# Node-table prologue reworked: GpSimd centring in place of full normalisation, the row scale applied when the tables leave PSUM, and the table_a stores moved to the SP queue

A Trainium2 kernel in raw Bass, reviewed for correctness before it was run.

## The reference

~~~python
import numpy as np
import jax
import jax.numpy as jnp
def _softmax(x, axis=-1):
    return jax.nn.softmax(x, axis=axis)
def _gelu(x):
    return jax.nn.gelu(x, approximate=True)
def _silu(x):
    return jax.nn.silu(x)
def _sigmoid(x):
    return jax.nn.sigmoid(x)
def _layernorm(x, axis=-1, eps=1e-05):
    m = jnp.mean(x, axis=axis, keepdims=True)
    v = jnp.var(x, axis=axis, keepdims=True)
    return (x - m) / jnp.sqrt(v + eps)
def _scatter_add(tgt, idx, src, axis=0):
    return tgt.at[idx].add(src)
def _segment_sum(src, seg, n):
    return jax.ops.segment_sum(src, seg, n)
kernel_name = 'mk_gnn_preln_d1_gnn_r8_d2d58e'
def setup_inputs(seed: int=0):
    np.random.seed(seed)
    _w = jnp.asarray
    def _rec_inputs():
        import jax
        import jax.numpy as jnp
        _gk = jax.random.key(seed)
        x = -0.000202 + 1 * jax.random.normal(jax.random.fold_in(_gk, 1), (12500, 128), jnp.float32)
        src = jax.random.randint(jax.random.fold_in(_gk, 2), (200000,), 0, 12500, jnp.int32)
        dst = jax.random.randint(jax.random.fold_in(_gk, 3), (200000,), 0, 12500, jnp.int32)
        _o = jnp.argsort(dst, stable=True)
        src = src[_o]
        dst = dst[_o]
        edge_attr_128 = 0.000133148 + 1.00009 * jax.random.normal(jax.random.fold_in(_gk, 12), (200000, 128), jnp.float32)
        return (x, src, dst, edge_attr_128)
    x, src, dst, edge_attr_128 = _rec_inputs()
    def _L0_gnn_setup():
        import jax, jax.numpy as jnp
        import numpy as np
        N_NODES = 6250
        N_EDGES = 100000
        H = 128
        LN_EPS = 1e-05
        def _layernorm(h, gamma, beta):
            mu = jnp.mean(h, axis=-1, keepdims=True)
            var = jnp.mean(jnp.square(h - mu), axis=-1, keepdims=True)
            return gamma * (h - mu) * jax.lax.rsqrt(var + LN_EPS) + beta
        key = jax.random.key(seed)
        ks = jax.random.split(key, 8)
        x = jax.random.normal(ks[0], (N_NODES, H), dtype=jnp.float32)
        senders = jax.random.randint(ks[1], (N_EDGES,), 0, N_NODES, dtype=jnp.int32)
        receivers = jax.random.randint(ks[2], (N_EDGES,), 0, N_NODES, dtype=jnp.int32)
        edge_feat = jax.random.normal(ks[3], (N_EDGES, H), dtype=jnp.float32)
        lim = 1.0 / np.sqrt(3 * H)
        W1 = jax.random.uniform(ks[4], (3 * H, H), minval=-lim, maxval=lim, dtype=jnp.float32)
        b1 = jax.random.uniform(ks[5], (H,), minval=-lim, maxval=lim, dtype=jnp.float32)
        ln_gamma = jnp.ones((H,), dtype=jnp.float32)
        ln_beta = jnp.zeros((H,), dtype=jnp.float32)
        return {'x': x, 'senders': senders, 'receivers': receivers, 'edge_feat': edge_feat, 'W1': W1, 'b1': b1, 'ln_gamma': ln_gamma, 'ln_beta': ln_beta}
    _L0_gnn_all = _L0_gnn_setup()
    _L0_gnn_in = {k: v for k, v in _L0_gnn_all.items() if k in ('W1', 'b1', 'ln_gamma', 'ln_beta')}
    del _L0_gnn_all
    return {'x': x, 'src': src, 'dst': dst, 'edge_attr_128': edge_attr_128, 'L0_gnn_W1': _L0_gnn_in['W1'], 'L0_gnn_b1': _L0_gnn_in['b1'], 'L0_gnn_ln_gamma': _L0_gnn_in['ln_gamma'], 'L0_gnn_ln_beta': _L0_gnn_in['ln_beta']}
def reference(x, src, dst, edge_attr_128, L0_gnn_W1, L0_gnn_b1, L0_gnn_ln_gamma, L0_gnn_ln_beta):
    import jax
    import jax.numpy as jnp
    def _L0_gnn_ref(x, senders, receivers, edge_feat, W1, b1, ln_gamma, ln_beta):
        import jax, jax.numpy as jnp
        import numpy as np
        N_NODES = 6250
        N_EDGES = 100000
        H = 128
        LN_EPS = 1e-05
        def _layernorm(h, gamma, beta):
            mu = jnp.mean(h, axis=-1, keepdims=True)
            var = jnp.mean(jnp.square(h - mu), axis=-1, keepdims=True)
            return gamma * (h - mu) * jax.lax.rsqrt(var + LN_EPS) + beta
        cat = jnp.concatenate((x[senders], x[receivers], edge_feat), axis=-1)
        msg = jax.nn.relu(cat @ W1 + b1)
        aggr = jax.ops.segment_sum(msg, receivers, num_segments=x.shape[0])
        h = aggr + x
        return _layernorm(h, ln_gamma, ln_beta)
    h = jnp.maximum(_layernorm(x, axis=-1), 0.0)
    x = x + _L0_gnn_ref(h, src, dst, edge_attr_128, L0_gnn_W1, L0_gnn_b1, L0_gnn_ln_gamma, L0_gnn_ln_beta)
    return x
_drawn_inputs = setup_inputs
def setup_inputs(seed=0):
    import zlib
    import numpy as np
    out = dict(_drawn_inputs(seed))
    spreads = {'L0_gnn_ln_gamma': (1.0, 0.2), 'L0_gnn_ln_beta': (0.0, 0.1)}
    factors = {}
    for name, (base, spread) in spreads.items():
        noise = np.random.default_rng([zlib.crc32(name.encode()), seed]).standard_normal(out[name].shape)
        drawn = base * np.exp(spread * noise) if base else spread * noise
        out[name] = jnp.asarray(drawn.astype(out[name].dtype))
    for name, factor in factors.items():
        out[name] = (out[name] * factor).astype(out[name].dtype)
    return out
~~~

## The kernel before

This version passed the check below.

Parts that the change does not touch are left out, as marked.

~~~python
from contextlib import ExitStack
import concourse.bass as bass
from concourse import mybir
F32 = mybir.dt.float32
I32 = mybir.dt.int32
ALU = mybir.AluOpType
ACT = mybir.ActivationFunctionType
AX = mybir.AxisListType
P = 128
H = 128
EPS = 1e-5
SUB = 4
GROUP = P * SUB
UNROLL = 4
WIN = 64
LEAD = 128
AHEAD = 5
WIDE = 512
CHUNK = 7
DVE_BLOCKS = 3
def past(value, n):
    return not isinstance(value, int) or value >= n
def build(nc, x, src, dst, edge_attr, w1, b1, gamma, beta, out):
    N, E = x.shape[0], edge_attr.shape[0]
    BLOCKS = -(-N // P)
    LAST_ROWS = N - (BLOCKS - 1) * P
    FULL_GROUPS = E // GROUP
    GROUPS = -(-E // GROUP)
    ROUNDS = -(-GROUPS // UNROLL)
    TAIL_START = E - GROUP
    TAIL_DONE = (FULL_GROUPS * GROUP - TAIL_START) // SUB
    QUADS = 4
    ROWS = -(-GROUPS // QUADS)
    ID_ROWS = QUADS * ROWS
    PER_GROUP = P // UNROLL
    CHUNKS = BLOCKS // CHUNK
    ALL_BLOCKS = ROUNDS - 1 + AHEAD
    WIDES = -(-(BLOCKS * P) // WIDE)
    ID_LOADS = 2 + ROWS - (FULL_GROUPS - (QUADS - 1) * ROWS)
    LEFT = GROUPS - (ROUNDS - 1) * UNROLL
# ... lines 41 to 44 left out
    table_a = nc.dram_tensor("table_a", (BLOCKS * P, H), F32)
    table_b = nc.dram_tensor("table_b", (ALL_BLOCKS * P, H), F32)
    ctx = ExitStack()
    with ctx:
        def sb(name, shape, dt=F32):
            return ctx.enter_context(nc.sbuf_tensor(name, shape, dt))
        def bank(name):
            return ctx.enter_context(nc.psum_tensor(name, [P, 512], F32))
        def sem(name):
            return ctx.enter_context(nc.semaphore(name))
# ... lines 55 to 59 left out
        base_i = sb("base_i", [1, ID_ROWS], I32)
        scale_all = sb("scale_all", [P, ALL_BLOCKS])
        shift_all = sb("shift_all", [P, ALL_BLOCKS])
        ident = sb("ident", [P, P])
        ones = sb("ones", [P, P])
        zeros = sb("zeros", [P, P])
        eps = sb("eps", [P, 1])
        count = sb("count", [P, WIDE])
        w_a = sb("w_a", [P, H])
        w_b = sb("w_b", [P, H])
        w_c = sb("w_c", [P, H])
        b1_all = sb("b1_all", [P, H])
        gamma_all = sb("gamma_all", [P, H])
        beta_all = sb("beta_all", [P, H])
        flag = sb("flag", [1, 1], I32)
        normal = sb("normal", [P, 2, CHUNK, H])
        h_cols = sb("h_cols", [P, 2, CHUNK, P])
        a_out = sb("a_out", [P, 2, CHUNK, H])
        b_first = sb("b_first", [P, AHEAD, H])
        halves = sb("halves", [P, CHUNK, 6])
        pair_sum = sb("pair_sum", [P, CHUNK, 2])
        pair_gap = sb("pair_gap", [P, CHUNK])
        gap_sq = sb("gap_sq", [P, CHUNK])
        four_var = sb("four_var", [P, CHUNK])
        deviation = sb("deviation", [P, CHUNK])
        ids_at = ALL_BLOCKS * P - 4 * QUADS * GROUP
        ids_i = aggr[:, ids_at:ids_at + 2 * QUADS * GROUP].bitcast(I32).rearrange(
# ... lines 87 to 119 left out
        ps_turn = [[ps_edge[0], ps_edge[1]], [ps_hot[0], ps_hot[1]]]
        ps_tab = [[ps_pre[0], ps_pre[1]], [ps_sum, ps_fin]]
        ps_ids = [[ps_pre[0], ps_pre[1], ps_sum, ps_fin], [ps_edge[0], ps_edge[1], ps_hot[0], ps_hot[1]]]
        s_weights = sem("s_weights")
        s_ids = [sem("s_ids_src"), sem("s_ids_dst")]
        s_x = [sem("s_x0"), sem("s_x1")]
        s_pad = sem("s_pad")
        s_const = sem("s_const")
        s_cast = [sem("s_cast_src"), sem("s_cast_dst")]
        s_range = sem("s_range")
        s_diag = sem("s_diag")
        s_ids_turned = sem("s_ids_turned")
        s_ids_kept = sem("s_ids_kept")
        s_plan = sem("s_plan")
        s_plan_kept = sem("s_plan_kept")
        s_planned = sem("s_planned")
        s_vec = sem("s_vec")
        s_var = sem("s_var")
        s_dev = sem("s_dev")
        s_norm = sem("s_norm")
        s_normal_dve = sem("s_normal_dve")
        s_normal_pool = sem("s_normal_pool")
        s_turned = sem("s_turned")
        s_h_cols = sem("s_h_cols")
        s_tab = sem("s_tab")
        s_a_kept = sem("s_a_kept")
        s_a_stored = [sem("s_a_stored0"), sem("s_a_stored1")]
        s_b_first = sem("s_b_first")
        s_b_first_kept = sem("s_b_first_kept")
        s_b_stored = sem("s_b_stored")
        s_zero = sem("s_zero")
        s_gate_pool = sem("s_gate_pool")
        s_gate_dve = sem("s_gate_dve")
        s_edges = [sem(f"s_edges{u}") for u in range(UNROLL)]
        s_b_win = [sem(f"s_b_win{u}") for u in range(UNROLL)]
# ... lines 155 to 194 left out
        block = ctx.enter_context(nc.Block())
        def node_rows(tensor, c):
            return tensor[bass.ds(c * (CHUNK * P), CHUNK * P), :].rearrange("(b p) f -> p b f", p=P)
        def group_rows(start):
            return edge_attr[bass.ds(start, GROUP), :].rearrange("(p k) f -> p (k f)", p=P)
        def start_of(i, u):
            if isinstance(i, int) and i * UNROLL + u >= FULL_GROUPS:
                return TAIL_START
            return i * (UNROLL * GROUP) + u * GROUP
        def x_block(b):
            return x_all[:, bass.ds(b, 1), :].rearrange("p o f -> p (o f)")
        def before(i, u):
# ... lines 207 to 210 left out
        def _(sp):
            def load_x(c, par):
                if not isinstance(c, int) or c < CHUNKS - 1:
                    sp.dma_start(x_all[:, bass.ds(c * CHUNK, CHUNK), :], node_rows(x, c)).then_inc(s_x[par], 16)
                else:
                    first = (CHUNKS - 1) * CHUNK
                    sp.dma_start(x_all[:, first:BLOCKS - 1, :],
                                 x[first * P:(BLOCKS - 1) * P, :].rearrange("(b p) f -> p b f", p=P)
                                 ).then_inc(s_x[par], 16)
                    sp.wait_ge(s_pad, 1)
                    sp.dma_start(x_all[0:LAST_ROWS, BLOCKS - 1, :], x[(BLOCKS - 1) * P:N, :]
                                 ).then_inc(s_x[par], 16)
            def load_ids(a, ids):
                full = FULL_GROUPS - (QUADS - 1) * ROWS
# ... lines 225 to 230 left out
                for r in range(full, ROWS):
                    sp.dma_start(ids_i[r:r + 1, a, QUADS - 1, :],
                                 ids[TAIL_START:E].rearrange("(r e) -> r e", r=1)).then_inc(s_ids[a], 16)
            load_x(0, 0)
            load_ids(1, dst)
            load_x(1, 1)
            load_ids(0, src)
            sp.dma_start(w_a[:, :], w1[0:H, :]).then_inc(s_weights, 16)
            sp.dma_start(w_b[:, :], w1[H:2 * H, :]).then_inc(s_weights, 16)
            sp.dma_start(w_c[:, :], w1[2 * H:3 * H, :]).then_inc(s_weights, 16)
            for tile, row in ((b1_all, b1), (gamma_all, gamma), (beta_all, beta)):
                sp.dma_start(tile[:, :], row.rearrange("(o f) -> o f", o=1).to_broadcast([P, H])
                             ).then_inc(s_weights, 16)
            with sp.Fori(1, CHUNKS // 2 - 1) as pair:
                for par in range(2):
                    sp.wait_ge(s_x[par], pair * 16)
                    load_x(pair * 2 + par, par)
            for par in range(2):
                sp.wait_ge(s_x[par], (CHUNKS // 2 - 1) * 16)
                load_x(CHUNKS - 2 + par, par)
            sp.wait_ge(s_planned, 3)
            crooked = sp.value_load(flag[0:1, 0:1], min_val=0, max_val=ID_ROWS)
            with sp.If(crooked < 1):
                def step(i, u):
                    g = i * UNROLL + u
                    if past(i, 1):
                        sp.wait_ge(s_edge_turned, g - UNROLL + 1)
                    sp.dma_start(edges[:, u, :], group_rows(start_of(i, u))).then_inc(s_edges[u], 16)
                    if past(i, 1):
                        sp.wait_ge(s_pre, g - UNROLL + 1)
                    if u == 0:
                        sp.wait_ge(s_b_stored, 16 if isinstance(i, int) and i < 2 else (i - 1) * 16)
                    base = sp.value_load(base_i[0:1, bass.ds(g, 1)], min_val=0, max_val=N - 1)
                    sp.dma_start(b_win[0:WIN, u, :], table_b[bass.ds(base, WIN), :]).then_inc(s_b_win[u], 16)
                sp.wait_ge(s_zero, 1)
                for i in range(3):
                    for u in range(UNROLL):
                        step(i, u)
                with sp.Fori(3, ROUNDS - 1) as i:
                    for u in range(UNROLL):
                        step(i, u)
                    sp.wait_ge(s_out, i - 2)
                    sp.dma_start(out[bass.ds((i - 3) * P, P), :], out_rows[:, :]).then_inc(s_out_stored, 16)
                for u in range(LEFT):
                    step(ROUNDS - 1, u)
# ... lines 276 to 281 left out
            with sp.Else():
                def load(g, start):
                    sp.wait_ge(g_turned, g)
                    sp.dma_start(edges[:, 0, :], group_rows(start)).then_inc(g_edges, 16)
                with sp.Fori(0, FULL_GROUPS) as g:
                    load(g, g * GROUP)
                load(FULL_GROUPS, TAIL_START)
                with sp.Fori(0, BLOCKS - 1) as b:
                    sp.wait_ge(s_out, b + 1)
                    sp.dma_start(out[bass.ds(b * P, P), :], out_rows[:, :]).then_inc(s_out_stored, 16)
                sp.wait_ge(s_out, BLOCKS)
                sp.dma_start(out[(BLOCKS - 1) * P:N, :], out_rows[0:LAST_ROWS, :]).then_inc(s_out_stored, 16)
                sp.wait_ge(s_out_stored, BLOCKS * 16)
        def normalise(eng, c, par, k):
            b = c * CHUNK + k
            return eng.tensor_scalar(normal[:, par, k, :], x_block(b), scale_all[:, bass.ds(b, 1)],
                                     shift_all[:, bass.ds(b, 1)], ALU.mult, ALU.add)
        @block.gpsimd
        def _(pool):
            pool.memset(ident[:, :], 0.0).then_inc(s_const, 1)
            pool.memset(ones[:, :], 1.0).then_inc(s_const, 1)
            pool.iota(even[:, :], pattern=[[ROWS * PER_GROUP, QUADS]], base=0, channel_multiplier=PER_GROUP,
                      allow_small_or_imprecise_dtypes=True).then_inc(s_const, 1)
            pool.memset(eps[:, :], EPS).then_inc(s_const, 1)
            pool.wait_ge(s_const, 4)
            pool.affine_select(out=ident[:, :], in_=ident[:, :], compare_op=ALU.not_equal, fill=1.0,
                               base=0, pattern=[[-1, P]], channel_multiplier=1).then_inc(s_const, 1)
            pool.memset(x_all[:, BLOCKS - 1:ALL_BLOCKS, :], 0.0).then_inc(s_pad, 1)
            pool.iota(count[:, :], pattern=[[1, WIDE]], base=0, channel_multiplier=0,
                      allow_small_or_imprecise_dtypes=True)
            pool.memset(scale_all[:, BLOCKS:ALL_BLOCKS], 0.0)
            pool.memset(shift_all[:, BLOCKS:ALL_BLOCKS], 0.0)
            pool.memset(zeros[:, :], 0.0)
            pool.memset(b_win[:, :, :], 0.0)
            pool.memset(onehot[:, :, :, :], 0.0).then_inc(s_zero, 1)
            def chunk(c, par):
                pool.wait_ge(s_norm, c + 1)
                if past(c, 2):
                    pool.wait_ge(s_turned, c - 1)
                for k in range(DVE_BLOCKS, CHUNK):
                    ins = normalise(pool, c, par, k)
                ins.then_inc(s_normal_pool, 1)
            chunk(0, 0)
            chunk(1, 1)
            with pool.Fori(1, CHUNKS // 2) as pair:
                for par in range(2):
                    chunk(pair * 2 + par, par)
            pool.wait_ge(s_planned, 3)
            crooked = pool.value_load(flag[0:1, 0:1], min_val=0, max_val=ID_ROWS)
            for par in range(2):
                pool.wait_ge(s_a_stored[par], (CHUNKS // 2) * 16)
            with pool.If(crooked < 1):
                def step(i, u):
# ... lines 335 to 338 left out
                    for k in range(SUB):
                        pool.indirect_dma_start(
                            a_rows[:, u, k, :], None, table_a[:, :],
                            bass.IndirectOffsetOnAxis(ap=picks[:, u, k:k + 1], axis=0),
                        ).then_inc(s_a_rows[u][k], 16)
# ... lines 344 to 350 left out
            with pool.Else():
                pool.wait_ge(s_b_stored, (BLOCKS - AHEAD + 1) * 16)
                with pool.Fori(0, GROUPS) as g:
                    pool.wait_ge(g_picks, (g + 1) * 2)
# ... lines 355 to 366 left out
        def _(pe):
            pe.wait_ge(s_const, 5)
            def turn_ids(a):
                pe.wait_ge(s_cast[a], 1)
                for q in range(QUADS):
                    for k in range(SUB):
                        mm = pe.transpose(ps_ids[a][q][:, k * ROWS:(k + 1) * ROWS],
                                          ids_f[0:ROWS, a, q, k::SUB], ident[0:ROWS, 0:ROWS])
                    mm.then_inc(s_ids_turned, 1)
            turn_ids(1)
# ... lines 377 to 379 left out
            for q in range(QUADS):
                pe.matmul(ps_sum[:, q * ROWS:(q + 1) * ROWS], ones[0:ROWS, :], diagonal[0:ROWS, q, 0:ROWS],
                          start=True, stop=True)
            for q in range(QUADS):
                mm = pe.matmul(ps_fin[0:1, 0:1], bad[0:ROWS, q:q + 1], ones[0:ROWS, 0:1],
                               start=(q == 0), stop=(q == QUADS - 1))
            mm.then_inc(s_plan, 1)
            pe.wait_ge(s_weights, 96)
            def turn_chunk(c, par):
                pe.wait_ge(s_normal_dve, c + 1)
                pe.wait_ge(s_normal_pool, c + 1)
                if past(c, 2):
                    pe.wait_ge(s_h_cols, c - 1)
                for k in range(CHUNK):
                    mm = pe.transpose(ps_turn[par][k // 4][:, (k % 4) * P:(k % 4 + 1) * P],
                                      normal[:, par, k, :], ident[:, :])
                mm.then_inc(s_turned, 1)
            def table_chunk(c, par):
                pe.wait_ge(s_h_cols, c + 1)
                if past(c, 2):
                    pe.wait_ge(s_a_kept, c - 1)
                for k in range(CHUNK):
                    mm = pe.matmul(ps_tab[par][k // 4][:, (k % 4) * H:(k % 4 + 1) * H],
                                   h_cols[:, par, k, :], w_a[:, :], start=True, stop=True)
                mm.then_inc(s_tab, 1)
            turn_chunk(0, 0)
            turn_chunk(1, 1)
            table_chunk(0, 0)
            pe.wait_ge(s_plan_kept, 1)
            for k in range(AHEAD):
                mm = pe.matmul(ps_tab[1][k // 4][:, (k % 4) * H:(k % 4 + 1) * H],
                               h_cols[:, 0, k, :], w_b[:, :], start=True, stop=True)
            mm.then_inc(s_b_first, 1)
            pe.wait_ge(s_b_first_kept, 1)
            with pe.Fori(1, CHUNKS // 2) as pair:
                for par in range(2):
                    turn_chunk(pair * 2 + par, par)
                    table_chunk(pair * 2 + par - 1, 1 - par)
            table_chunk(CHUNKS - 1, 1)
            pe.wait_ge(s_planned, 3)
            crooked = pe.value_load(flag[0:1, 0:1], min_val=0, max_val=ID_ROWS)
            pe.wait_ge(s_h_cols, CHUNKS)
            pe.wait_ge(s_a_kept, CHUNKS)
            def turn_total(b):
                pe.wait_ge(s_staged, b + 1)
                if past(b, 1):
                    pe.wait_ge(s_total, b)
                pe.transpose(ps_total, staged[:, :], ident[:, :]).then_inc(s_fin_turned, 1)
            def turn_hb(j):
                pe.wait_ge(s_hb, j + 1)
                if past(j, 1):
                    pe.wait_ge(s_b_kept, j)
                pe.transpose(ps_hb, hb_rows[:, :], ident[:, :]).then_inc(s_hb_turned, 1)
            def table_b_block(j):
                pe.wait_ge(s_hb_cols, j + 1)
# ... lines 435 to 502 left out
            with pe.Else():
# ... lines 504 to 507 left out
                with pe.Fori(0, GROUPS) as g:
# ... lines 509 to 518 left out
                    mm.then_inc(g_pre, 1)
                    with pe.Fori(0, WIDES) as w:
                        pe.wait_ge(g_msg, g + 1)
                        pe.wait_ge(g_hot, g * WIDES + w + 1)
# ... lines 523 to 526 left out
                        mm.then_inc(g_sum, 1)
                with pe.Fori(0, BLOCKS) as b:
                    turn_total(b)
        @block.scalar
        def _(act):
            act.wait_ge(s_const, 5)
            def deviate_chunk(c):
                act.wait_ge(s_var, c + 1)
                if past(c, 1):
                    act.wait_ge(s_norm, c)
                act.activation(deviation[:, :], four_var[:, :], ACT.Sqrt, bias=eps[:, 0:1], scale=0.25
                               ).then_inc(s_dev, 1)
            def h_columns(c, par):
                act.wait_ge(s_turned, c + 1)
                if past(c, 2):
                    act.wait_ge(s_tab, c - 1)
                act.activation(h_cols[:, par, 0:4, :].rearrange("p b n -> p (b n)"), ps_turn[par][0][:, :], ACT.Relu)
                act.activation(h_cols[:, par, 4:CHUNK, :].rearrange("p b n -> p (b n)"),
                               ps_turn[par][1][:, 0:(CHUNK - 4) * P], ACT.Relu).then_inc(s_h_cols, 1)
            def keep_a(c, par, half):
                act.wait_ge(s_tab, c + 1)
                if past(half, 1):
                    act.wait_ge(s_a_stored[par], half * 16)
                for m in range(2):
                    nb = min(4, CHUNK - 4 * m)
                    ins = act.activation(a_out[:, par, 4 * m:4 * m + nb, :].rearrange("p b f -> p (b f)"),
                                         ps_tab[par][m][:, 0:nb * H], ACT.Copy)
                ins.then_inc(s_a_kept, 1)
                act.wait_ge(s_a_kept, c + 1)
                act.dma_start(node_rows(table_a, c), a_out[:, par, :, :]).then_inc(s_a_stored[par], 16)
            deviate_chunk(0)
            for a, ids, at in ((1, dst_f, 0), (0, src_f, QUADS)):
                if a == 0:
                    act.wait_ge(s_ids[0], ID_LOADS * 16)
                    act.activation(ids_f[0:ROWS, 0, :, :], ids_i[0:ROWS, 0, :, :], ACT.Copy).then_inc(s_cast[0], 1)
                for q in range(QUADS):
                    act.wait_ge(s_ids_turned, at + q + 1)
                    act.activation(ids[:, q * ROWS:(q + 1) * ROWS, :].rearrange("p r k -> p k r"),
                                   ps_ids[a][q][:, 0:SUB * ROWS].rearrange("p (k r) -> p k r", k=SUB),
                                   ACT.Copy).then_inc(s_ids_kept, 1)
            deviate_chunk(1)
            h_columns(0, 0)
            deviate_chunk(2)
            h_columns(1, 1)
            keep_a(0, 0, 0)
            act.wait_ge(s_b_first_kept, 1)
            act.dma_start(table_b[0:AHEAD * P, :].rearrange("(b p) f -> p b f", p=P), b_first[:, :, :]
                          ).then_inc(s_b_stored, 16)
            with act.Fori(1, CHUNKS // 2 - 1) as pair:
                for par in range(2):
                    c = pair * 2 + par
                    deviate_chunk(c + 1)
                    h_columns(c, par)
                    keep_a(c - 1, 1 - par, pair - 1 + par)
            c = CHUNKS - 2
            deviate_chunk(c + 1)
            h_columns(c, 0)
            keep_a(c - 1, 1, CHUNKS // 2 - 2)
            h_columns(c + 1, 1)
            keep_a(c, 0, CHUNKS // 2 - 1)
            keep_a(c + 1, 1, CHUNKS // 2 - 1)
            act.wait_ge(s_planned, 3)
            crooked = act.value_load(flag[0:1, 0:1], min_val=0, max_val=ID_ROWS)
# ... lines 590 to 592 left out
            def stage(b):
                if past(b, 1):
                    act.wait_ge(s_fin_turned, b)
                    act.wait_ge(s_total, b)
                act.activation(staged[:, :], aggr[:, bass.ds(b * P, P)], ACT.Copy).then_inc(s_staged, 1)
                h_of(h_again[:, :], b).then_inc(s_h_again, 1)
            def deviate(b):
# ... lines 600 to 603 left out
            def h_ahead(j):
                if past(j, 1):
                    act.wait_ge(s_hb_turned, j)
                h_of(hb_rows[:, :], j + AHEAD).then_inc(s_hb, 1)
            def store_b(j):
                act.wait_ge(s_b_kept, j + 1)
                act.dma_start(table_b[bass.ds((j + AHEAD) * P, P), :], b_rows[:, :]).then_inc(s_b_stored, 16)
            with act.If(crooked < 1):
                def columns(i, u):
                    g = i * UNROLL + u
                    act.wait_ge(s_edge_turned, g + 1)
                    if past(g, 2):
                        act.wait_ge(s_pre, g - 1)
                    act.activation(edge_cols[:, u % 2, :], ps_edge[u % 2][:, :], ACT.Copy).then_inc(s_edge_cols, 1)
                    act.wait_ge(s_hot_turned, g + 1)
                    act.activation(onehot_cols[:, u % 2, :], ps_hot[u % 2][:, :], ACT.Copy).then_inc(s_hot_cols, 1)
                def relu(i, u):
                    act.wait_ge(s_z, i * UNROLL + u + 1)
# ... lines 622 to 649 left out
            with act.Else():
                with act.Fori(0, BLOCKS - AHEAD) as j:
                    h_ahead(j)
                    store_b(j)
                with act.Fori(0, GROUPS) as g:
                    act.wait_ge(g_turned, g + 1)
                    act.activation(edge_cols[:, 0, :], ps_edge[0][:, :], ACT.Copy).then_inc(g_cols, 1)
                    act.wait_ge(g_z2, g + 1)
                    act.activation(msg[:, 0, :, :], msg[:, 0, :, :], ACT.Relu).then_inc(g_msg, 1)
                act.wait_ge(g_added, GROUPS * WIDES)
                with act.Fori(0, BLOCKS) as b:
                    stage(b)
                    deviate(b)
        @block.vector
        def _(dve):
            def statistics(c, par, half):
                loads = 1 if not isinstance(c, int) or c < CHUNKS - 1 else 2
                dve.wait_ge(s_x[par], (half + loads) * 16)
                for k in range(CHUNK):
                    ins = dve.bn_stats(halves[:, k, :], x_block(c * CHUNK + k))
                ins.then_inc(s_vec, 1)
                dve.wait_ge(s_vec, c * 4 + 1)
                if past(c, 1):
                    dve.wait_ge(s_norm, c)
                dve.tensor_tensor(pair_gap[:, :], halves[:, :, 1], halves[:, :, 4], ALU.subtract).then_inc(s_vec, 1)
                dve.tensor_tensor(pair_sum[:, :, :], halves[:, :, 1:3], halves[:, :, 4:6], ALU.add)
                dve.wait_ge(s_vec, c * 4 + 2)
                dve.tensor_tensor(gap_sq[:, :], pair_gap[:, :], pair_gap[:, :], ALU.mult).then_inc(s_vec, 1)
                dve.wait_ge(s_vec, c * 4 + 3)
                if past(c, 1):
                    dve.wait_ge(s_dev, c)
                dve.scalar_tensor_tensor(out=four_var[:, :], in0=pair_sum[:, :, 1], scalar=4.0 / H,
                                         in1=gap_sq[:, :], op0=ALU.mult, op1=ALU.add).then_inc(s_var, 1)
            def scale_and_shift(c):
                at = bass.ds(c * CHUNK, CHUNK)
                dve.wait_ge(s_dev, c + 1)
                dve.reciprocal(scale_all[:, at], deviation[:, :]).then_inc(s_vec, 1)
                dve.wait_ge(s_vec, c * 4 + 4)
                dve.scalar_tensor_tensor(out=shift_all[:, at], in0=pair_sum[:, :, 0], scalar=-0.5,
                                         in1=scale_all[:, at], op0=ALU.mult, op1=ALU.mult).then_inc(s_norm, 1)
            def chunk(c, par):
                dve.wait_ge(s_norm, c + 1)
                if past(c, 2):
                    dve.wait_ge(s_turned, c - 1)
                for k in range(DVE_BLOCKS):
                    ins = normalise(dve, c, par, k)
                ins.then_inc(s_normal_dve, 1)
            statistics(0, 0, 0)
            dve.wait_ge(s_ids[1], ID_LOADS * 16)
            dve.tensor_copy(ids_f[0:ROWS, 1, :, :], ids_i[0:ROWS, 1, :, :]).then_inc(s_cast[1], 1)
            scale_and_shift(0)
            chunk(0, 0)
            dve.wait_ge(s_cast[1], 1)
            dve.tensor_reduce(lowest[0:ROWS, :], ids_f[0:ROWS, 1, :, :], AX.X, ALU.min).then_inc(s_range, 1)
            dve.tensor_reduce(highest[0:ROWS, :], ids_f[0:ROWS, 1, :, :], AX.X, ALU.max).then_inc(s_range, 1)
            statistics(1, 1, 0)
            dve.wait_ge(s_range, 2)
            dve.wait_ge(s_const, 5)
            for q in range(QUADS):
                ins = dve.tensor_scalar(diagonal[0:ROWS, q, 0:ROWS], ident[0:ROWS, 0:ROWS], lowest[0:ROWS, q:q + 1],
                                        None, ALU.mult)
            ins.then_inc(s_diag, 1)
            dve.tensor_tensor(highest[0:ROWS, :], highest[0:ROWS, :], lowest[0:ROWS, :], ALU.subtract
                              ).then_inc(s_range, 1)
            dve.tensor_tensor(even[0:ROWS, :], lowest[0:ROWS, :], even[0:ROWS, :], ALU.subtract
                              ).then_inc(s_range, 1)
            dve.wait_ge(s_range, 4)
            dve.tensor_scalar(highest[0:ROWS, :], highest[0:ROWS, :], float(WIN), None, ALU.is_ge
                              ).then_inc(s_range, 1)
            dve.tensor_tensor(even[0:ROWS, :], even[0:ROWS, :], even[0:ROWS, :], ALU.mult).then_inc(s_range, 1)
            dve.wait_ge(s_range, 6)
            dve.scalar_tensor_tensor(out=bad[0:ROWS, :], in0=even[0:ROWS, :], scalar=float(LEAD * LEAD),
                                     in1=highest[0:ROWS, :], op0=ALU.is_gt, op1=ALU.max).then_inc(s_diag, 1)
            scale_and_shift(1)
            chunk(1, 1)
            statistics(2, 0, 1)
            scale_and_shift(2)
            dve.wait_ge(s_plan, 1)
            dve.tensor_copy(base_i[:, :], ps_sum[0:1, 0:ID_ROWS]).then_inc(s_planned, 1)
            dve.tensor_copy(flag[:, :], ps_fin[0:1, 0:1]).then_inc(s_planned, 1)
            dve.tensor_copy(base_all[:, :], ps_sum[:, 0:ID_ROWS]).then_inc(s_plan_kept, 1)
            dve.wait_ge(s_ids_kept, QUADS)
            dve.memset(dst_f[0:TAIL_DONE, FULL_GROUPS, :], -1.0).then_inc(s_planned, 1)
            dve.wait_ge(s_b_first, 1)
            dve.wait_ge(s_weights, 96)
            for m, nb in enumerate((4, AHEAD - 4)):
                ins = dve.tensor_tensor(b_first[:, 4 * m:4 * m + nb, :],
                                        ps_tab[1][m][:, 0:nb * H].rearrange("p (b f) -> p b f", b=nb),
                                        b1_all[:, :].unsqueeze(1).to_broadcast([P, nb, H]), ALU.add)
            ins.then_inc(s_b_first_kept, 1)
            with dve.Fori(1, CHUNKS // 2 - 1) as pair:
                chunk(pair * 2, 0)
                statistics(pair * 2 + 1, 1, pair)
                scale_and_shift(pair * 2 + 1)
                chunk(pair * 2 + 1, 1)
                statistics(pair * 2 + 2, 0, pair + 1)
                scale_and_shift(pair * 2 + 2)
            chunk(CHUNKS - 2, 0)
            statistics(CHUNKS - 1, 1, CHUNKS // 2 - 1)
            scale_and_shift(CHUNKS - 1)
            chunk(CHUNKS - 1, 1)
            dve.wait_ge(s_planned, 3)
            crooked = dve.value_load(flag[0:1, 0:1], min_val=0, max_val=ID_ROWS)
            dve.wait_ge(s_zero, 1)
            dve.wait_ge(s_ids_kept, 2 * QUADS)
            def hb_columns(j):
                dve.wait_ge(s_hb_turned, j + 1)
                if past(j, 1):
                    dve.wait_ge(s_b_tab, j)
                dve.tensor_copy(hb_cols[:, :], ps_hb).then_inc(s_hb_cols, 1)
            def keep_b(j):
                dve.wait_ge(s_b_tab, j + 1)
                dve.wait_ge(s_b_stored, (j + 1) * 16)
                dve.tensor_tensor(b_rows[:, :], ps_b, b1_all[:, :], ALU.add).then_inc(s_b_kept, 1)
            def add_h(b):
                dve.wait_ge(s_fin_turned, b + 1)
                dve.wait_ge(s_h_again, b + 1)
                if past(b, 1):
                    dve.wait_ge(s_o_vec, b * 5)
                dve.tensor_tensor(total[:, :], ps_total, h_again[:, :], ALU.add).then_inc(s_total, 1)
                dve.wait_ge(s_total, b + 1)
                dve.bn_stats(o_halves[:, :], total[:, :]).then_inc(s_o_vec, 1)
# ... lines 772 to 774 left out
            def finish(b):
                dve.wait_ge(s_o_dev, b + 1)
                dve.reciprocal(o_scale[:, :], o_dev[:, :]).then_inc(s_o_vec, 1)
                if past(b, 1):
                    dve.wait_ge(s_out_stored, b * 16)
                dve.wait_ge(s_o_vec, b * 5 + 2)
                dve.tensor_scalar(out_rows[:, :], total[:, :], o_moments[:, 0:1], o_scale[:, 0:1],
                                  ALU.subtract, ALU.mult).then_inc(s_o_vec, 1)
                dve.wait_ge(s_o_vec, b * 5 + 3)
                dve.tensor_tensor(out_rows[:, :], out_rows[:, :], gamma_all[:, :], ALU.mult).then_inc(s_o_vec, 1)
                dve.wait_ge(s_o_vec, b * 5 + 4)
                dve.tensor_tensor(out_rows[:, :], out_rows[:, :], beta_all[:, :], ALU.add).then_inc(s_o_vec, 1)
                dve.wait_ge(s_o_vec, b * 5 + 5)
                dve.tensor_tensor(out_rows[:, :], out_rows[:, :], x_block(b), ALU.add).then_inc(s_out, 1)
            with dve.If(crooked < 1):
                def pick(i, u):
# ... lines 791 to 801 left out
                def add_a(i, u):
# ... lines 803 to 808 left out
                    dve.tensor_tensor(msg[:, u % 2, :, :].rearrange("p k f -> p (k f)"), ps_pre[u % 2][:, :],
                                      a_rows[:, u, :, :].rearrange("p k f -> p (k f)"), ALU.add).then_inc(s_z, 1)
                def add_sums(i, u):
                    g = i * UNROLL + u
# ... lines 813 to 816 left out
                    at = aggr[:, bass.ds(base, WIN)]
                    dve.tensor_tensor(at, ps_sums[u % 2], at, ALU.add).then_inc(s_added, 1)
                def clear(j):
                    dve.tensor_copy(aggr[:, bass.ds((j + AHEAD) * P, P)], zeros[:, :])
# ... lines 821 to 842 left out
                dve.tensor_tensor(dst_f[:, :, :], dst_f[:, :, :],
                                  base_all[:, :].unsqueeze(2).to_broadcast([P, ID_ROWS, SUB]),
                                  ALU.subtract).then_inc(s_rel, 1)
                dve.memset(aggr[:, 0:AHEAD * P], 0.0)
                dve.wait_ge(s_rel, 1)
# ... lines 848 to 859 left out
            with dve.Else():
# ... lines 861 to 864 left out
                with dve.Fori(0, GROUPS) as g:
# ... lines 866 to 869 left out
                    dve.tensor_copy(picks[:, 0, :], senders).then_inc(g_picks, 1)
                    dve.tensor_scalar(picks[:, 1, :], receivers, 0.0, None, ALU.max).then_inc(g_picks, 1)
                    dve.wait_ge(g_pre, g + 1)
                    for k in range(2 * SUB):
# ... lines 874 to 876 left out
                    dve.tensor_tensor(z, ps_pre[0][:, :], a_rows[:, 0, :, :].rearrange("p k f -> p (k f)"),
                                      ALU.add).then_inc(g_z, 1)
                    dve.wait_ge(g_z, g + 1)
                    dve.tensor_tensor(z, z, a_rows[:, 1, :, :].rearrange("p k f -> p (k f)"), ALU.add
                                      ).then_inc(g_z2, 1)
                    with dve.Fori(0, WIDES) as w:
                        dve.wait_ge(g_added, g * WIDES + w)
                        dve.wait_ge(g_rel, g * WIDES + w)
                        for k in range(SUB):
                            ins = dve.tensor_scalar(onehot[:, k, :, :].rearrange("p k n -> p (k n)"), count[:, :],
                                                    receivers[:, k:k + 1], None, ALU.is_equal)
                        ins.then_inc(g_hot, 1)
                        dve.wait_ge(g_hot, g * WIDES + w + 1)
                        dve.tensor_scalar(receivers, receivers, -float(WIDE), None, ALU.add).then_inc(g_rel, 1)
                        dve.wait_ge(g_sum, g * WIDES + w + 1)
                        at = aggr[:, bass.ds(w * WIDE, WIDE)]
                        dve.tensor_tensor(at, ps_sum[:, :], at, ALU.add).then_inc(g_added, 1)
                with dve.Fori(0, BLOCKS) as b:
                    add_h(b)
                    finish(b)
_INS = ["x", "src", "dst", "edge_attr_128", "L0_gnn_W1", "L0_gnn_b1", "L0_gnn_ln_gamma", "L0_gnn_ln_beta"]
def kernel(**inputs):
# ... lines 899 to 904 left out
    for name in _INS:
        a = _np.ascontiguousarray(inputs[name])
        arrays[f"in_{name}"] = a
        args.append(nc.dram_tensor(f"in_{name}", a.shape, _mybir.dt.from_np(a.dtype), kind="ExternalInput").ap())
    shape = inputs["x"].shape
    args.append(nc.dram_tensor("out_0", shape, _mybir.dt.float32, kind="ExternalOutput").ap())
# ... lines 911 to 914 left out
~~~

## The change

The prologue no longer normalises every block before the transpose. GpSimd subtracts the row mean for a whole chunk in one instruction. Because the reciprocal deviation is positive it commutes with relu and the matmul, so it is multiplied in per node row when the table leaves PSUM. That evacuation is split between VectorE (blocks 0 to 3) and ScalarE (blocks 4 to 6). SP takes over the `table_a` stores, interleaved with x loads that run ahead by `X_LEAD` pairs, which frees ScalarE time.

~~~diff
--- before.py
+++ after.py
@@ -13,12 +13,12 @@
 GROUP = P * SUB
 UNROLL = 4
 WIN = 64
 LEAD = 128
+X_LEAD = 3
 AHEAD = 5
 WIDE = 512
 CHUNK = 7
-DVE_BLOCKS = 3
 def past(value, n):
     return not isinstance(value, int) or value >= n
 def build(nc, x, src, dst, edge_attr, w1, b1, gamma, beta, out):
     N, E = x.shape[0], edge_attr.shape[0]
@@ -71,9 +71,10 @@
         b1_all = sb("b1_all", [P, H])
         gamma_all = sb("gamma_all", [P, H])
         beta_all = sb("beta_all", [P, H])
         flag = sb("flag", [1, 1], I32)
-        normal = sb("normal", [P, 2, CHUNK, H])
+        centred = sb("centred", [P, 2, CHUNK, H])
+        mean = sb("mean", [P, CHUNK])
         h_cols = sb("h_cols", [P, 2, CHUNK, P])
         a_out = sb("a_out", [P, 2, CHUNK, H])
         b_first = sb("b_first", [P, AHEAD, H])
         halves = sb("halves", [P, CHUNK, 6])
@@ -135,15 +136,16 @@
         s_planned = sem("s_planned")
         s_vec = sem("s_vec")
         s_var = sem("s_var")
         s_dev = sem("s_dev")
+        s_mean = sem("s_mean")
+        s_scale = sem("s_scale")
         s_norm = sem("s_norm")
-        s_normal_dve = sem("s_normal_dve")
-        s_normal_pool = sem("s_normal_pool")
+        s_centred = sem("s_centred")
         s_turned = sem("s_turned")
         s_h_cols = sem("s_h_cols")
         s_tab = sem("s_tab")
-        s_a_kept = sem("s_a_kept")
+        s_a_kept = [sem("s_a_kept_dve"), sem("s_a_kept_act")]
         s_a_stored = [sem("s_a_stored0"), sem("s_a_stored1")]
         s_b_first = sem("s_b_first")
         s_b_first_kept = sem("s_b_first_kept")
         s_b_stored = sem("s_b_stored")
@@ -240,15 +242,28 @@
             sp.dma_start(w_c[:, :], w1[2 * H:3 * H, :]).then_inc(s_weights, 16)
             for tile, row in ((b1_all, b1), (gamma_all, gamma), (beta_all, beta)):
                 sp.dma_start(tile[:, :], row.rearrange("(o f) -> o f", o=1).to_broadcast([P, H])
                              ).then_inc(s_weights, 16)
-            with sp.Fori(1, CHUNKS // 2 - 1) as pair:
+            def next_x(pair, par):
+                sp.wait_ge(s_x[par], pair * 16)
+                load_x(pair * 2 + par, par)
+            def store_a(pair, par):
+                for kept in s_a_kept:
+                    sp.wait_ge(kept, pair * 2 + par + 1)
+                sp.dma_start(node_rows(table_a, pair * 2 + par), a_out[:, par, :, :]).then_inc(s_a_stored[par], 16)
+            for pair in range(1, X_LEAD):
                 for par in range(2):
-                    sp.wait_ge(s_x[par], pair * 16)
-                    load_x(pair * 2 + par, par)
+                    next_x(pair, par)
+            with sp.Fori(0, CHUNKS // 2 - 1 - X_LEAD) as pair:
+                for par in range(2):
+                    store_a(pair, par)
+                    next_x(pair + X_LEAD, par)
             for par in range(2):
-                sp.wait_ge(s_x[par], (CHUNKS // 2 - 1) * 16)
-                load_x(CHUNKS - 2 + par, par)
+                store_a(CHUNKS // 2 - 1 - X_LEAD, par)
+                next_x(CHUNKS // 2 - 1, par)
+            with sp.Fori(CHUNKS // 2 - X_LEAD, CHUNKS // 2) as pair:
+                for par in range(2):
+                    store_a(pair, par)
             sp.wait_ge(s_planned, 3)
             crooked = sp.value_load(flag[0:1, 0:1], min_val=0, max_val=ID_ROWS)
             with sp.If(crooked < 1):
                 def step(i, u):
@@ -291,12 +306,8 @@
                     sp.dma_start(out[bass.ds(b * P, P), :], out_rows[:, :]).then_inc(s_out_stored, 16)
                 sp.wait_ge(s_out, BLOCKS)
                 sp.dma_start(out[(BLOCKS - 1) * P:N, :], out_rows[0:LAST_ROWS, :]).then_inc(s_out_stored, 16)
                 sp.wait_ge(s_out_stored, BLOCKS * 16)
-        def normalise(eng, c, par, k):
-            b = c * CHUNK + k
-            return eng.tensor_scalar(normal[:, par, k, :], x_block(b), scale_all[:, bass.ds(b, 1)],
-                                     shift_all[:, bass.ds(b, 1)], ALU.mult, ALU.add)
         @block.gpsimd
         def _(pool):
             pool.memset(ident[:, :], 0.0).then_inc(s_const, 1)
             pool.memset(ones[:, :], 1.0).then_inc(s_const, 1)
@@ -314,14 +325,14 @@
             pool.memset(zeros[:, :], 0.0)
             pool.memset(b_win[:, :, :], 0.0)
             pool.memset(onehot[:, :, :, :], 0.0).then_inc(s_zero, 1)
             def chunk(c, par):
-                pool.wait_ge(s_norm, c + 1)
+                pool.wait_ge(s_mean, c + 1)
                 if past(c, 2):
                     pool.wait_ge(s_turned, c - 1)
-                for k in range(DVE_BLOCKS, CHUNK):
-                    ins = normalise(pool, c, par, k)
-                ins.then_inc(s_normal_pool, 1)
+                pool.tensor_tensor(centred[:, par, :, :], x_all[:, bass.ds(c * CHUNK, CHUNK), :],
+                                   mean[:, :].unsqueeze(2).to_broadcast([P, CHUNK, H]), ALU.subtract
+                                   ).then_inc(s_centred, 1)
             chunk(0, 0)
             chunk(1, 1)
             with pool.Fori(1, CHUNKS // 2) as pair:
                 for par in range(2):
@@ -385,20 +396,20 @@
                                start=(q == 0), stop=(q == QUADS - 1))
             mm.then_inc(s_plan, 1)
             pe.wait_ge(s_weights, 96)
             def turn_chunk(c, par):
-                pe.wait_ge(s_normal_dve, c + 1)
-                pe.wait_ge(s_normal_pool, c + 1)
+                pe.wait_ge(s_centred, c + 1)
                 if past(c, 2):
                     pe.wait_ge(s_h_cols, c - 1)
                 for k in range(CHUNK):
                     mm = pe.transpose(ps_turn[par][k // 4][:, (k % 4) * P:(k % 4 + 1) * P],
-                                      normal[:, par, k, :], ident[:, :])
+                                      centred[:, par, k, :], ident[:, :])
                 mm.then_inc(s_turned, 1)
             def table_chunk(c, par):
                 pe.wait_ge(s_h_cols, c + 1)
                 if past(c, 2):
-                    pe.wait_ge(s_a_kept, c - 1)
+                    for kept in s_a_kept:
+                        pe.wait_ge(kept, c - 1)
                 for k in range(CHUNK):
                     mm = pe.matmul(ps_tab[par][k // 4][:, (k % 4) * H:(k % 4 + 1) * H],
                                    h_cols[:, par, k, :], w_a[:, :], start=True, stop=True)
                 mm.then_inc(s_tab, 1)
@@ -418,9 +429,10 @@
             table_chunk(CHUNKS - 1, 1)
             pe.wait_ge(s_planned, 3)
             crooked = pe.value_load(flag[0:1, 0:1], min_val=0, max_val=ID_ROWS)
             pe.wait_ge(s_h_cols, CHUNKS)
-            pe.wait_ge(s_a_kept, CHUNKS)
+            for kept in s_a_kept:
+                pe.wait_ge(kept, CHUNKS)
             def turn_total(b):
                 pe.wait_ge(s_staged, b + 1)
                 if past(b, 1):
                     pe.wait_ge(s_total, b)
@@ -532,9 +544,9 @@
             act.wait_ge(s_const, 5)
             def deviate_chunk(c):
                 act.wait_ge(s_var, c + 1)
                 if past(c, 1):
-                    act.wait_ge(s_norm, c)
+                    act.wait_ge(s_scale, c)
                 act.activation(deviation[:, :], four_var[:, :], ACT.Sqrt, bias=eps[:, 0:1], scale=0.25
                                ).then_inc(s_dev, 1)
             def h_columns(c, par):
                 act.wait_ge(s_turned, c + 1)
@@ -546,15 +558,13 @@
             def keep_a(c, par, half):
                 act.wait_ge(s_tab, c + 1)
                 if past(half, 1):
                     act.wait_ge(s_a_stored[par], half * 16)
-                for m in range(2):
-                    nb = min(4, CHUNK - 4 * m)
-                    ins = act.activation(a_out[:, par, 4 * m:4 * m + nb, :].rearrange("p b f -> p (b f)"),
-                                         ps_tab[par][m][:, 0:nb * H], ACT.Copy)
-                ins.then_inc(s_a_kept, 1)
-                act.wait_ge(s_a_kept, c + 1)
-                act.dma_start(node_rows(table_a, c), a_out[:, par, :, :]).then_inc(s_a_stored[par], 16)
+                act.wait_ge(s_scale, c + 1)
+                for k in range(4, CHUNK):
+                    ins = act.activation(a_out[:, par, k, :], ps_tab[par][1][:, (k - 4) * H:(k - 3) * H],
+                                         ACT.Copy, scale=scale_all[:, bass.ds(c * CHUNK + k, 1)])
+                ins.then_inc(s_a_kept[1], 1)
             deviate_chunk(0)
             for a, ids, at in ((1, dst_f, 0), (0, src_f, QUADS)):
                 if a == 0:
                     act.wait_ge(s_ids[0], ID_LOADS * 16)
@@ -568,9 +578,9 @@
             h_columns(0, 0)
             deviate_chunk(2)
             h_columns(1, 1)
             keep_a(0, 0, 0)
-            act.wait_ge(s_b_first_kept, 1)
+            act.wait_ge(s_b_first_kept, 2)
             act.dma_start(table_b[0:AHEAD * P, :].rearrange("(b p) f -> p b f", p=P), b_first[:, :, :]
                           ).then_inc(s_b_stored, 16)
             with act.Fori(1, CHUNKS // 2 - 1) as pair:
                 for par in range(2):
@@ -667,39 +677,39 @@
                 dve.wait_ge(s_x[par], (half + loads) * 16)
                 for k in range(CHUNK):
                     ins = dve.bn_stats(halves[:, k, :], x_block(c * CHUNK + k))
                 ins.then_inc(s_vec, 1)
-                dve.wait_ge(s_vec, c * 4 + 1)
+                dve.wait_ge(s_vec, c * 3 + 1)
                 if past(c, 1):
-                    dve.wait_ge(s_norm, c)
-                dve.tensor_tensor(pair_gap[:, :], halves[:, :, 1], halves[:, :, 4], ALU.subtract).then_inc(s_vec, 1)
-                dve.tensor_tensor(pair_sum[:, :, :], halves[:, :, 1:3], halves[:, :, 4:6], ALU.add)
-                dve.wait_ge(s_vec, c * 4 + 2)
+                    dve.wait_ge(s_centred, c)
+                dve.tensor_tensor(pair_sum[:, :, :], halves[:, :, 1:3], halves[:, :, 4:6], ALU.add).then_inc(s_vec, 1)
+                dve.tensor_tensor(pair_gap[:, :], halves[:, :, 1], halves[:, :, 4], ALU.subtract)
+                dve.wait_ge(s_vec, c * 3 + 2)
+                dve.tensor_scalar(mean[:, :], pair_sum[:, :, 0], 0.5, None, ALU.mult).then_inc(s_mean, 1)
                 dve.tensor_tensor(gap_sq[:, :], pair_gap[:, :], pair_gap[:, :], ALU.mult).then_inc(s_vec, 1)
-                dve.wait_ge(s_vec, c * 4 + 3)
+                dve.wait_ge(s_vec, c * 3 + 3)
                 if past(c, 1):
                     dve.wait_ge(s_dev, c)
                 dve.scalar_tensor_tensor(out=four_var[:, :], in0=pair_sum[:, :, 1], scalar=4.0 / H,
                                          in1=gap_sq[:, :], op0=ALU.mult, op1=ALU.add).then_inc(s_var, 1)
             def scale_and_shift(c):
                 at = bass.ds(c * CHUNK, CHUNK)
                 dve.wait_ge(s_dev, c + 1)
-                dve.reciprocal(scale_all[:, at], deviation[:, :]).then_inc(s_vec, 1)
-                dve.wait_ge(s_vec, c * 4 + 4)
-                dve.scalar_tensor_tensor(out=shift_all[:, at], in0=pair_sum[:, :, 0], scalar=-0.5,
+                dve.reciprocal(scale_all[:, at], deviation[:, :]).then_inc(s_scale, 1)
+                dve.wait_ge(s_scale, c + 1)
+                dve.scalar_tensor_tensor(out=shift_all[:, at], in0=mean[:, :], scalar=-1.0,
                                          in1=scale_all[:, at], op0=ALU.mult, op1=ALU.mult).then_inc(s_norm, 1)
-            def chunk(c, par):
-                dve.wait_ge(s_norm, c + 1)
-                if past(c, 2):
-                    dve.wait_ge(s_turned, c - 1)
-                for k in range(DVE_BLOCKS):
-                    ins = normalise(dve, c, par, k)
-                ins.then_inc(s_normal_dve, 1)
+            def keep_a(c, par, half):
+                dve.wait_ge(s_tab, c + 1)
+                if past(half, 1):
+                    dve.wait_ge(s_a_stored[par], half * 16)
+                dve.tensor_tensor(a_out[:, par, 0:4, :], ps_tab[par][0][:, :].rearrange("p (b f) -> p b f", b=4),
+                                  scale_all[:, bass.ds(c * CHUNK, 4)].unsqueeze(2).to_broadcast([P, 4, H]), ALU.mult
+                                  ).then_inc(s_a_kept[0], 1)
             statistics(0, 0, 0)
             dve.wait_ge(s_ids[1], ID_LOADS * 16)
             dve.tensor_copy(ids_f[0:ROWS, 1, :, :], ids_i[0:ROWS, 1, :, :]).then_inc(s_cast[1], 1)
             scale_and_shift(0)
-            chunk(0, 0)
             dve.wait_ge(s_cast[1], 1)
             dve.tensor_reduce(lowest[0:ROWS, :], ids_f[0:ROWS, 1, :, :], AX.X, ALU.min).then_inc(s_range, 1)
             dve.tensor_reduce(highest[0:ROWS, :], ids_f[0:ROWS, 1, :, :], AX.X, ALU.max).then_inc(s_range, 1)
             statistics(1, 1, 0)
@@ -720,11 +730,11 @@
             dve.wait_ge(s_range, 6)
             dve.scalar_tensor_tensor(out=bad[0:ROWS, :], in0=even[0:ROWS, :], scalar=float(LEAD * LEAD),
                                      in1=highest[0:ROWS, :], op0=ALU.is_gt, op1=ALU.max).then_inc(s_diag, 1)
             scale_and_shift(1)
-            chunk(1, 1)
             statistics(2, 0, 1)
             scale_and_shift(2)
+            keep_a(0, 0, 0)
             dve.wait_ge(s_plan, 1)
             dve.tensor_copy(base_i[:, :], ps_sum[0:1, 0:ID_ROWS]).then_inc(s_planned, 1)
             dve.tensor_copy(flag[:, :], ps_fin[0:1, 0:1]).then_inc(s_planned, 1)
             dve.tensor_copy(base_all[:, :], ps_sum[:, 0:ID_ROWS]).then_inc(s_plan_kept, 1)
@@ -734,21 +744,23 @@
             dve.wait_ge(s_weights, 96)
             for m, nb in enumerate((4, AHEAD - 4)):
                 ins = dve.tensor_tensor(b_first[:, 4 * m:4 * m + nb, :],
                                         ps_tab[1][m][:, 0:nb * H].rearrange("p (b f) -> p b f", b=nb),
-                                        b1_all[:, :].unsqueeze(1).to_broadcast([P, nb, H]), ALU.add)
+                                        scale_all[:, 4 * m:4 * m + nb].unsqueeze(2).to_broadcast([P, nb, H]), ALU.mult)
             ins.then_inc(s_b_first_kept, 1)
+            dve.wait_ge(s_b_first_kept, 1)
+            dve.tensor_tensor(b_first[:, :, :], b_first[:, :, :],
+                              b1_all[:, :].unsqueeze(1).to_broadcast([P, AHEAD, H]), ALU.add).then_inc(s_b_first_kept, 1)
             with dve.Fori(1, CHUNKS // 2 - 1) as pair:
-                chunk(pair * 2, 0)
-                statistics(pair * 2 + 1, 1, pair)
-                scale_and_shift(pair * 2 + 1)
-                chunk(pair * 2 + 1, 1)
-                statistics(pair * 2 + 2, 0, pair + 1)
-                scale_and_shift(pair * 2 + 2)
-            chunk(CHUNKS - 2, 0)
+                for par in range(2):
+                    c = pair * 2 + par
+                    statistics(c + 1, 1 - par, pair + par)
+                    scale_and_shift(c + 1)
+                    keep_a(c - 1, 1 - par, pair - 1 + par)
             statistics(CHUNKS - 1, 1, CHUNKS // 2 - 1)
             scale_and_shift(CHUNKS - 1)
-            chunk(CHUNKS - 1, 1)
+            for c in range(CHUNKS - 3, CHUNKS):
+                keep_a(c, c % 2, c // 2)
             dve.wait_ge(s_planned, 3)
             crooked = dve.value_load(flag[0:1, 0:1], min_val=0, max_val=ID_ROWS)
             dve.wait_ge(s_zero, 1)
             dve.wait_ge(s_ids_kept, 2 * QUADS)
~~~

## The check

The check is the build for the chip, then a run in the instruction-level simulator with its race detector on. The run must end, and the outputs must be finite and agree with the reference within bounds. The ways it can end:

A. it passes
B. a data race: two accesses to the same memory (SBUF, PSUM or DRAM) that nothing orders, a PSUM bank conflict among them
C. a semaphore race: a wait that different increments can meet, or an increment or clear that is not ordered with a wait and can change what the wait sees
D. deadlock or hang: instructions wait on each other for ever, whether the build finds the cycle, the simulator stops, or the run times out
E. NaN or inf turns up in an output or on the way
F. wrong values: finite, but they differ from the reference by more than the check allows
G. a read of memory that was never written or still holds another tile's data, or an access out of bounds
H. the build refuses the kernel: no space, an operand or instruction that the hardware rules do not allow, or a check of the builder such as low-precision accumulation
I. the chip stops the program with an error

## The review, before the run

Sizes: BLOCKS = 98, CHUNKS = 14 (7 pairs), AHEAD = 5, 102 scale columns.

**Least trusted: `statistics`, buffer `pair_gap`.** The order is now:
- `pair_sum` with `.then_inc(s_vec, 1)`, reaching 3c+2.
- `pair_gap`, with no increment.
- `dve.wait_ge(s_vec, c * 3 + 2)`.
- `mean`, which increments `s_mean`.
- `gap_sq = pair_gap * pair_gap`, reaching 3c+3.

The wait for 3c+2 is met by `pair_sum`, which was issued before `pair_gap`. No wait between the write of `pair_gap` and its read by `gap_sq` covers that write. For c = 0, `s_vec` is 2 as soon as `pair_sum` completes, whatever the state of `pair_gap`.

The old order put the increment on `pair_gap` and left `pair_sum` bare. `pair_sum` was read only after the wait on the later `gap_sq`, so both were covered. The swap made `mean` safe and uncovered `gap_sq`.

The Trainium skill's VectorE page says that VectorE program order does not make a same-engine read-after-write safe without a semaphore. It also says that one intervening VectorE op removed the stale read on silicon, and `mean` stands between here. The chip might therefore give right values, but a detector that demands an ordering edge has none. The rest of the kernel waits on every other visible same-engine dependency, for example with `s_range`, `s_o_vec`, `g_z`, and the new `s_b_first_kept` wait.

**Other buffers**
- `mean`: GpSimd reads it after `s_mean >= c+1`. VectorE rewrites it only after `s_centred >= c`. The read in `scale_and_shift` is covered by the waits on `gap_sq` and `s_scale`. Safe.
- `halves`, `gap_sq`, `four_var`: later `s_vec` waits and `s_dev` cover reuse. Three `s_vec` increments per chunk match the c*3 waits.
- `deviation`: ScalarE rewrites it after `s_scale >= c`, when the reciprocal has read it. Safe.
- `shift_all`: nothing shown waits on `s_norm` any more. ScalarE's `keep_a(13)` waits for `s_a_stored[1] >= 96`, so chunk 11 is stored. That store needs VectorE's `keep_a(11)`, issued after `scale_and_shift(13)`. Later reads are ordered.
- `centred`: `s_turned >= c-1` guards reuse and `s_centred` guards the transpose. Safe.
- `a_out`: the engines write disjoint blocks. Both wait for the store of chunk c-2, and SP waits for both `s_a_kept` entries. Safe.
- PSUM: VectorE reads `ps_tab[par][0]` and ScalarE reads `ps_tab[par][1]`, which are separate banks. PE waits on both counters before reuse.
- `b_first`: the multiply brings the count to 1, which releases PE. The add follows a wait and brings it to 2, which ScalarE awaits. Safe.

**Counts and deadlock**
- Loads: chunks 0–1, 2–5, 6–11 in the loop, then 12 and 13. `s_x[1]` ends at 8*16 = 128, which statistics(13) expects.
- Stores: pairs 0–2, 3, 4–6, so 7 per parity and 112, which GpSimd awaits.
- Load c waits for store c-6, which needs VectorE's `keep_a(c-6)`. That comes after statistics(c-4), so no cycle.
- VectorE `keep_a(0)` precedes the plan copies. PE's table_chunk(0) does not wait for `s_plan_kept`, so it can finish. No cycle.
- VectorE `keep_a` covers 0, then 1–10, then 11–13, matching ScalarE.

**Numerics and build**
- relu((x-m)/d) = relu(x-m)/d for positive d, and the scale sits on the node partition. The zero padding stays finite because of eps.
- `b_first` uses scale columns 0–4, all in chunk 0.
- VectorE's multiply has one PSUM operand. GpSimd touches only SBUF. A per-partition scale on ScalarE's Copy is an ordinary operand.
- `mean` adds 28 bytes per partition and two net semaphores. A stale name in omitted lines is a small risk.

Chances: A 25%, B 65%, C 2%, D 2%, E 0.5%, F 1.5%, G 1%, H 2.5%, I 0.5%.

Forecast: B

## The result

The version failed with a data race.

~~~text
RaceCondition: Single-core race (core 0)
READ(pair_gap) without proper synchronization with prior op WRITE(pair_gap) which is DVE instruction #9, but this READ is only synchronized with DVE instructions through #8.
Prior Instruction I-2336 : DVE TensorTensor out=[dt.float32@pair_gap_set:[[7, 128], [1, 7]]] in=[dt.float32@halves_set+1:[[42, 128], [6, 7]], dt.float32@halves_set+4:[[42, 128], [6, 7]]] op=AluOpType.subtract 
Current Instruction I-2339 : DVE TensorTensor out=[dt.float32@gap_sq_set:[[7, 128], [1, 7]]] in=[dt.float32@pair_gap_set:[[7, 128], [1, 7]], dt.float32@pair_gap_set:[[7, 128], [1, 7]]] op=AluOpType.mult  update:S[s_vec]++1
~~~

## The repair

A later version passed the same check. Against the failing version:

~~~diff
--- before.py
+++ after.py
@@ -675,20 +675,20 @@
             def statistics(c, par, half):
                 loads = 1 if not isinstance(c, int) or c < CHUNKS - 1 else 2
                 dve.wait_ge(s_x[par], (half + loads) * 16)
                 for k in range(CHUNK):
                     ins = dve.bn_stats(halves[:, k, :], x_block(c * CHUNK + k))
                 ins.then_inc(s_vec, 1)
                 dve.wait_ge(s_vec, c * 3 + 1)
                 if past(c, 1):
                     dve.wait_ge(s_centred, c)
+                dve.tensor_tensor(pair_gap[:, :], halves[:, :, 1], halves[:, :, 4], ALU.subtract)
                 dve.tensor_tensor(pair_sum[:, :, :], halves[:, :, 1:3], halves[:, :, 4:6], ALU.add).then_inc(s_vec, 1)
-                dve.tensor_tensor(pair_gap[:, :], halves[:, :, 1], halves[:, :, 4], ALU.subtract)
                 dve.wait_ge(s_vec, c * 3 + 2)
                 dve.tensor_scalar(mean[:, :], pair_sum[:, :, 0], 0.5, None, ALU.mult).then_inc(s_mean, 1)
                 dve.tensor_tensor(gap_sq[:, :], pair_gap[:, :], pair_gap[:, :], ALU.mult).then_inc(s_vec, 1)
                 dve.wait_ge(s_vec, c * 3 + 3)
                 if past(c, 1):
                     dve.wait_ge(s_dev, c)
                 dve.scalar_tensor_tensor(out=four_var[:, :], in0=pair_sum[:, :, 1], scalar=4.0 / H,
                                          in1=gap_sq[:, :], op0=ALU.mult, op1=ALU.add).then_inc(s_var, 1)
             def scale_and_shift(c):
~~~

## Why

The fault is in `statistics`. The failing version issues these lines in this order:
- `dve.tensor_tensor(pair_sum[:, :, :], ..., ALU.add).then_inc(s_vec, 1)`
- `dve.tensor_tensor(pair_gap[:, :], ..., ALU.subtract)`, with no increment
- `dve.wait_ge(s_vec, c * 3 + 2)`
- the `mean` instruction, which increments `s_mean`
- `dve.tensor_tensor(gap_sq[:, :], pair_gap[:, :], pair_gap[:, :], ALU.mult)`

The last of the seven `bn_stats` brings `s_vec` to 3c+1, and `pair_sum` brings it to 3c+2. The wait is therefore met once `pair_sum` has completed. `pair_gap` is issued after `pair_sum` and increments nothing, so the wait says nothing about it. No other wait stands between it and `gap_sq`, which reads it.

The message can be counted out on the first call, `statistics(0, 0, 0)`, which opens the VectorE program. Leaving waits out of the count, the seven `bn_stats` are instructions 1 to 7, `pair_sum` is 8 and `pair_gap` is 9. The tool names the `pair_gap` write as "DVE instruction #9" and says the read "is only synchronized with DVE instructions through #8". Instruction 8 is the one whose increment met the wait. The "Current Instruction" is the multiply into `gap_sq`.

In the version before, the increment sat on `pair_gap` and the wait on 4c+2 covered it. The bare `pair_sum` came after it, and its first reader, the `four_var` instruction, stood behind a further wait on `gap_sq`. The change introduced `mean`, which reads `pair_sum` early. It moved `pair_sum` forward and gave it the increment, which left `pair_gap` bare behind it.

The repair moves one line: `pair_gap` is now issued before `pair_sum`. On the first trip `pair_gap` becomes 8 and `pair_sum` 9, and `pair_sum` still carries the increment. The unchanged wait for 3c+2 now reaches through instruction 9, so it covers both `mean`'s read of `pair_sum` and `gap_sq`'s read of `pair_gap`. No semaphore, count or threshold changes.

This is a cure and not merely a way to quiet the check. The Trainium skill's PSUM page says that VectorE's queue is strictly first in, first out and that an increment attached to an engine instruction fires on its completion. The kernel uses the same pattern when it puts one increment on the last of the seven `bn_stats`.

The rest of the change is not at fault, although the centring is what called for `mean`: GpSimd's centring, the scale applied on leaving PSUM, the SP stores, the split `s_a_kept`, and the step from four to three `s_vec` increments per chunk. The repair leaves all of it as it was, and that version passed.

The result printed for the failing run is one race report, so it gives no output values. Whether the values would have been right without the detector is not run. A second increment on `pair_gap`, with the thresholds renumbered, would also order the pair; it is not run.

## On a chip

Harm on a chip is possible in principle but not shown: the Trainium skill's VectorE page reports stale same-engine reads with no semaphore, and also that one intervening VectorE instruction removed them. Here the `mean` instruction stands between the write and the read, so the chip may well have returned right values, though that measurement does not establish an ordering guarantee. A stale read would put a wrong `pair_gap` into the variance and so into the row scales.

## The review in hindsight

The review forecast B and named the buffer, the two instructions and the wait that fails to order them. The deciding step was to ask which instruction meets the wait: "The wait for 3c+2 is met by `pair_sum`, which was issued before `pair_gap`." It also compared the old order and saw that the swap made `mean` safe while uncovering `gap_sq`.

It allowed that the intervening `mean` might keep the chip's values right, and still judged that a detector wanting an ordering edge would find none. The run bore that out.

There is one small gap. For the rewrite of `mean` it cites only the wait on `s_centred`, which covers GpSimd's read. VectorE's own read in `scale_and_shift` is ordered by something else: the next trip's `bn_stats` are issued after that read, and the wait on 3c+1 follows them. The conclusion that `mean` is safe stands.

## What to carry to other kernels

When two VectorE instructions share one increment, the increment must sit on the later-issued one, because on that engine the wait covers the instruction that met it and those issued before it, and nothing issued after it. Do not carry this over to DMAs: they can complete out of issue order even when one engine issued them, so a later DMA's increment need not cover an earlier one. After swapping neighbouring instructions or moving a `then_inc`, list every buffer written after the last counted increment and find the wait that stands before each reader. Do this for reads on the same engine too: on VectorE program order alone does not make a read-after-write safe, and the detector demands the edge.
